# A change to a kernel

A Trainium2 kernel in raw Bass. Each change is traced through the code before it is run; then its result is given, and at the end why.

## The inputs

From the reference program:

~~~python
kernel_name = 'mk_conv_preact_d2_conv_nchw64_c01b0d'
~~~

The reference program's inputs, by name, type and shape:

~~~text
x: float32 [4, 64, 256, 256]
L0_conv_w_hidden: float32 [384, 64]
L0_conv_b_hidden: float32 [384]
L0_conv_w_dw: float32 [384, 3, 3]
L0_conv_b_dw: float32 [384]
L0_conv_w_proj: float32 [64, 128]
L0_conv_b_proj: float32 [64]
L0_conv_ln_w: float32 [128]
L0_conv_ln_b: float32 [128]
L1_conv_w_reduce: float32 [64, 64]
L1_conv_b_reduce: float32 [64]
L1_conv_bn_gamma: float32 [64]
L1_conv_bn_beta: float32 [64]
L1_conv_w_span: float32 [9, 64]
L1_conv_b_span: float32 [9]
L1_conv_w_conv2: float32 [64, 64, 3, 3]
L1_conv_b_conv2: float32 [64]
~~~

## The kernel

This version passes the check below. Parts that the changes do not touch are left out, as marked.

~~~python
from contextlib import ExitStack
import numpy as np
import concourse.bass as bass
from concourse import mybir
ALU = mybir.AluOpType
ACT = mybir.ActivationFunctionType
AX_X = mybir.AxisListType.X
F32 = mybir.dt.float32
F16 = mybir.dt.float16
BF16 = mybir.dt.bfloat16
EXP_AND_LN = 6
RMAX = bass.bass_isa.ReduceOp.max
P = 128
C = 64
W = 256
WP = W + 2
# ... lines 17 to 22 stand in the diff
BN_EPS = 1e-5
WSCALE = 256.0
GCOL = 64
ORDER = [0, 2, 1, 3]
TAPS = [(dr, dc) for dr in (-1, 0, 1) for dc in (-1, 0, 1)]
def strips_of_layer1(strips):
    return (strips + 1 + 3) // 4 * 4
def build_program(nc, A, NI, S):
    NS = NI * S
    ROWS = NS * R
    NG = NS * 4
    NB = NS // 2
# ... lines 35 to 40 stand in the diff
        def sb(name, shape, dt=F32):
            return ctx.enter_context(nc.sbuf_tensor(name, shape, dt))
        def sem(name):
            return ctx.enter_context(nc.semaphore(name))
        bank_pair = [ctx.enter_context(nc.psum_tensor(f"banks{i}", [P, 2, 512], F32)) for i in range(4)]
        bank = [bank_pair[i // 2][:, i % 2, :] for i in range(8)]
        gn_scale = sb("gn_scale", [P, 2, NI])
        gn_bias = sb("gn_bias", [P, 2, NI])
        pair_avg = sb("pair_avg", [P, P])
# ... lines 50 to 58 stand in the diff
        imag_sign = sb("imag_sign", [P, 2])
# ... lines 60 to 80 stand in the diff
            loaded = ph.enter_context(nc.semaphore("weights_loaded"))
            step = ph.enter_context(nc.semaphore("weight_step"))
# ... lines 83 to 98 stand in the diff
                for r0 in range(R + ROWS, Y1R, 18):
                    k = min(18, Y1R - r0)
                    sp.dma_start(y1[:, r0:r0 + k, :], zrow[:, 0:k, :]).then_inc(stored, 16)
                    n += 16
# ... lines 103 to 108 stand in the diff
            @blk.vector
            def _(v):
                count = [0]
                def then(ins):
                    count[0] += 1
# ... lines 114 to 119 stand in the diff
                then(v.tensor_tensor(btap[:], btap[:], bd[:], ALU.add))
                then(v.scalar_tensor_tensor(w_dw[:], w_all[:], -1.0, w_all[:], ALU.mult, ALU.max))
                then(v.tensor_reduce(wmax[:, 0:1], w_dw[:].rearrange("p t o -> p (t o)"), AX_X, ALU.max))
                then(v.scalar_tensor_tensor(bh[:], btap[:], -1.0, btap[:], ALU.mult, ALU.max))
                then(v.tensor_reduce(wmax[:, 3:4], bh[:], AX_X, ALU.max))
# ... lines 125 to 127 left out
                then(v.tensor_scalar(inv_wscale[:], wmax[:, 2:3], 1.0 / WSCALE, None, ALU.mult))
                then(v.reciprocal(wmax[:, 0:1], inv_wscale[:]))
                then(v.tensor_scalar(w_all[:], w_all[:], wmax[:, 0:1], None, ALU.mult))
                then(v.tensor_copy(w_hi[:], w_all[:]))
                then(v.tensor_tensor(w_dw[:], w_all[:], w_hi[:], ALU.subtract))
                then(v.memset(w_lo_one[:], 0.0))
                then(v.tensor_copy(w_lo_pair[0:C], w_dw[0:C, 0:3, :]))
# ... lines 135 to 143 left out
        def group_norm_params(blk_sems, v, layer, mv, tmp):
            step, asked, answered, count = blk_sems
            def then(ins):
                count[0] += 1
                ins.then_inc(step, 1)
                v.wait_ge(step, count[0])
# ... lines 150 to 158 left out
            v.tensor_scalar(tmp[:, 2, :], tmp[:, 2, :], 0.0, GN_EPS, ALU.max, ALU.add).then_inc(asked, 1)
# ... lines 160 to 167 left out
        with ExitStack() as ph:
            CH = 2 * R
            NC = ROWS // (2 * CH)
            PER = NC // NI
            NST = CH * W // 512
            xc = ph.enter_context(nc.sbuf_tensor("xc", [P, 2, CH * W], F32))
            st = ph.enter_context(nc.sbuf_tensor("st", [P, NC, NST * 6], F32))
            mv = ph.enter_context(nc.sbuf_tensor("mv", [P, NI, 2], F32))
            tmp = ph.enter_context(nc.sbuf_tensor("tmp", [P, 3, NI], F32))
            loaded = [ph.enter_context(nc.semaphore(f"chunk_loaded{i}")) for i in range(2)]
            used = ph.enter_context(nc.semaphore("chunk_used"))
            step = ph.enter_context(nc.semaphore("gn0_step"))
            asked = ph.enter_context(nc.semaphore("gn0_asked"))
            answered = ph.enter_context(nc.semaphore("gn0_answered"))
            blk = ph.enter_context(nc.Block())
            @blk.sync
            def _(sp):
                def load(i, b, first):
                    rows = [1 + (2 * CH) * (i * 2 + b) + CH * h for h in range(2)]
                    if not first:
                        rows = [sp.snap(row) for row in rows]
                        sp.wait_ge(used, i * 2 + b - 1)
                    for h, row in enumerate(rows):
                        sp.dma_start(xc[C * h:C * h + C, b, :].rearrange("p (r w) -> p r w", w=W),
                                     A["x"][:, bass.ds(row, CH), :]).then_inc(loaded[b], 16)
# ... lines 193 to 199 left out
            def _(v):
                with v.Fori(0, NC // 2) as i:
                    for b in range(2):
                        v.wait_ge(loaded[b], i * 32 + 32)
                        for n in range(NST):
                            last = v.bn_stats(st[:, bass.ds(i * 2 + b, 1), 6 * n:6 * n + 6].rearrange("p a k -> p (a k)"),
                                              xc[:, b, 512 * n:512 * n + 512])
                        last.then_inc(used, 1)
                v.wait_ge(used, NC)
                for i in range(NI):
                    last = v.bn_aggr(mv[:, i, :], st[:, PER * i:PER * i + PER, :].rearrange("p a k -> p (a k)"))
                last.then_inc(step, 1)
# ... lines 212 to 227 left out
        with ExitStack() as ph:
            def tsb(name, shape, dt=F32):
                return ph.enter_context(nc.sbuf_tensor(name, shape, dt))
            def tsem(name):
                return ph.enter_context(nc.semaphore(name))
            SL = R + 3
            SLP = R + 4
            xr = [tsb(f"xr{b}", [P, SL, W]) for b in range(2)]
            x_res = [tsb(f"x_res{b}", [P, R, 2 * GCOL]) for b in range(2)]
            xn = tsb("xn", [P, W, SLP])
            hi_all = tsb("hi_all", [P, WP, SLP], F16)
            hl_all = tsb("hl_all", [P, WP, SLP], F16)
            hi_lo = [[tsb(f"hi_lo{b}_{d}", [P, WP, R], F16) for d in range(3)] for b in range(2)]
            hi_pair = [tsb(f"hi_pair{b}", [P, WP, R], F16) for b in range(2)]
            hi_ind = [tsb(f"hi_ind{b}", [P, WP, R], F16) for b in range(2)]
            hi_side = [tsb(f"hi_side{b}", [P, WP, R], F16) for b in range(2)]
            par = [tsb(f"par{b}", [P, 6]) for b in range(2)]
            ind = tsb("ind", [P, W, R], F16)
            qk = tsb("qk", [P, 4, KQ])
            q_re = tsb("q_re", [P, 512])
            q_im = tsb("q_im", [P, 512])
            k_swap = tsb("k_swap", [P, 512])
# ... lines 250 to 261 stand in the diff
            res_loaded = [tsem(f"res_loaded{b}") for b in range(2)]
            ind_loaded = tsem("ind_loaded")
            buffers_zeroed = tsem("buffers_zeroed")
            par_ready = tsem("par_ready")
            xn_made = tsem("xn_made")
            xn_masked = tsem("xn_masked")
            hi_made = tsem("hi_made")
            below_copied = tsem("below_copied")
            low_made = tsem("low_made")
# ... lines 271 to 276 stand in the diff
            q_split = tsem("q_split")
            q_im_ready = tsem("q_im_ready")
            k_read = tsem("k_read")
            u_made = tsem("u_made")
            u_step = tsem("u_step")
            u_summed = tsem("u_summed")
# ... lines 283 to 307 stand in the diff
                    with eng.Fori(1, NB) as i:
                        body(i, False)
# ... lines 310 to 312 left out
            def _(sp):
                def load(row, b):
                    sp.dma_start(xr[b][0:C, 1:SL, :], A["x"][:, bass.ds(row, R + 2), :]).then_inc(x_loaded[b], 16)
                    sp.dma_start(xr[b][C:P, 0:SL - 1, :], A["x"][:, bass.ds(row, R + 2), :]).then_inc(x_loaded[b], 16)
                def load_res(row, b):
                    for h in range(2):
                        sp.dma_start(x_res[b][C * h:C * h + C],
                                     A["x"][:, bass.ds(row, R), 2 * GCOL * h:2 * GCOL * h + 2 * GCOL]).then_inc(res_loaded[b], 16)
                def store(row, b):
                    for h in range(2):
                        sp.dma_start(y1[:, bass.ds(row, R), 2 * GCOL * h:2 * GCOL * h + 2 * GCOL],
                                     ys[b][C * h:C * h + C]).then_inc(y_stored[b], 16)
                def body(i, first):
                    for b in range(2):
                        if not (first and b == 0):
# ... lines 328 to 334 left out
                            sp.wait_ge(pair_ready, pairs_before)
                            load_res(of_res, 1 - b)
                            store(to, 1 - b)
                sp.dma_start(ind[:], A["ind"]).then_inc(ind_loaded, 16)
                sp.wait_ge(buffers_zeroed, 1)
# ... lines 340 to 343 left out
                sp.wait_ge(pair_ready, 2 * NS)
# ... lines 345 to 347 left out
                sp.wait_ge(x_loaded[0], 32 * (NS // 2) + 32)
                sp.wait_ge(res_loaded[0], 32 * (NS // 2) + 32)
# ... lines 350 to 366 stand in the diff
                        pool.wait_ge(stacks_ready, s + 0)
                    c0, c1 = W // 2 * half, W // 2 * half + W // 2
                    nc.gpsimd.tensor_tensor(hl_all[C:P, 1 + c0:1 + c1, 1:SL], xn[C:P, c0:c1, 0:SL - 1],
                                            hi_all[C:P, 1 + c0:1 + c1, 0:SL - 1], ALU.subtract).then_inc(low_made, 1)
                    pool.wait_ge(low_made, s * 2 + (half + 1))
                def imaginary(i, k, any_before):
                    pool.wait_ge(q_im_ready, i * 8 + k)
                    if any_before:
                        pool.wait_ge(u_step, i * 8 + (k - 1))
                    nc.gpsimd.tensor_tensor(u_im[:], q_im[:], k_swap[:], ALU.mult).then_inc(u_made, 1)
                    pool.wait_ge(u_made, i * 8 + k)
                    pool.wait_ge(k_read, i * 8 + k)
                    nc.gpsimd.tensor_tensor(u[:], u[:], u_im[:], ALU.add).then_inc(u_step, 1)
                def less_mean(i, k):
                    pool.wait_ge(means_ready, i * 8 + k)
# ... lines 382 to 418 stand in the diff
                def conv(b, out, tile):
                    n = 0
                    def one(src, dc, w):
                        nonlocal n
                        px = src[:, 16 * tile + dc + 1:16 * tile + dc + 17, :].rearrange("p c r -> p (c r)")
                        r = pe.matmul(out, px, w, start=n == 0, stop=n == 13)
# ... lines 425 to 451 stand in the diff
                    last.then_inc(inv_done, 1)
# ... lines 453 to 460 stand in the diff
                        cg = ORDER[k % 4]
                        if k % 4 == 0:
                            pe.wait_ge(stacks_ready, i * 2 + (b + 1))
                            pe.wait_ge(hi_made, i * 2 + (b + 1))
                        for t in range(4):
                            if t % 2 == 0 and not (first and k == 0):
                                pe.wait_ge(qk_copied, i * 16 + (2 * k - 1 + t // 2))
# ... lines 468 to 482 stand in the diff
                            pe.wait_ge(q_split, i * 8 + k)
                        pe.matmul(b_q[:], dft[:], qk[:, :, 0:P], start=True, stop=True)
                        pe.matmul(b_k[:], dft[:], qk[:, :, P:KQ], start=True, stop=True).then_inc(k_freq, 1)
# ... lines 486 to 499 stand in the diff
                def normed(s, b):
                    act.wait_ge(x_loaded[b], (s - b) * 16 + 32)
                    act.wait_ge(par_ready, s + 1)
# ... lines 503 to 528 stand in the diff
                        act.wait_ge(u_step, i * 8 + (k - 1))
                    act.copy(k_swap[C:P, :], b_k[0:C, :])
                    act.copy(k_swap[0:C, :], b_k[C:P, :]).then_inc(k_swapped, 1)
                    act.activation(q_im[0:C, :], b_q[C:P, :], ACT.Copy, scale=imag_sign[0:C, 0:1])
                    act.activation(q_im[C:P, :], b_q[C:P, :], ACT.Copy, scale=imag_sign[C:P, 1:2]).then_inc(q_im_ready, 1)
                    act.copy(q_re[0:C, :], b_q[0:C, :])
# ... lines 535 to 595 stand in the diff
            def _(v):
# ... lines 597 to 603 stand in the diff
                    v.wait_ge(par_ready, s + 1)
                    for p0, top, bottom in ((0, 1, SL - 1), (C, 0, SL - 2)):
                        for slot, col in ((top, 2), (bottom, 3)):
                            last = v.tensor_scalar(xn[p0:p0 + C, :, slot], xn[p0:p0 + C, :, slot],
                                                   par[b][p0:p0 + C, col:col + 1], None, ALU.mult)
# ... lines 609 to 615 stand in the diff
                        v.tensor_copy(hi_ind[b][C:P, 1:W + 1, 1:R - 1], ind[C:P, :, 1:R - 1])
                    v.wait_ge(hi_made, s + 1)
                    v.tensor_copy(hi_pair[b][:], hi_all[:, :, 1:1 + R])
                    v.tensor_copy(hi_ind[b][0:C], hi_all[0:C, :, 3:3 + R])
# ... lines 620 to 625 stand in the diff
                    v.wait_ge(low_made, s * 2 + 2)
# ... lines 627 to 711 stand in the diff
                params(0, 0)
                params(1, 1)
                masks(0, 0)
                high_stacks(0, 0)
                high_below(0, 0)
                both_stacks(0, 0)
                run(v, body, tail)
        tab1 = sb("tab1", [P, N1 + 2, 10])
        wr = sb("wr", [P, P])
        with ExitStack() as ph:
            def tsb(name, shape, dt=F32):
                return ph.enter_context(nc.sbuf_tensor(name, shape, dt))
            def tsem(name):
                return ph.enter_context(nc.semaphore(name))
# ... lines 726 to 746 left out
            def _(sp):
                for dst, name in ((wr[:], "w_reduceT"), (half_avg[:], "half_avg"), (vecs[:], "bn_vecs"),
                                  (tab1[:], "tab1")):
                    sp.dma_start(dst, A[name]).then_inc(w_loaded, 16)
                def load(i, b, first):
                    rows = [(i * 4 + b) * R + (R + 4 * h) for h in range(2)]
                    if not first:
                        rows = [sp.snap(row) for row in rows]
# ... lines 755 to 769 left out
            def _(pe):
# ... lines 771 to 774 left out
                pe.matmul(bank[1][:, 0:NI], wr[:], gn_bias[:, 1, :], start=True, stop=True).then_inc(answered, 1)
                def products(img, j, b, first):
                    i = img * (NQ // NI) + j
                    pe.wait_ge(y_loaded[b], i * 32 + 32)
                    for h in range(2):
                        bk = 2 + 2 * (b % 2) + h
                        if not (first and b < 2):
                            pe.wait_ge(r_read, i * 8 + (2 * b + h - 3))
                        last = pe.matmul(bank[bk][:], wrs[:, img, :], yc[b][:, 2 * h:2 * h + 2, :].rearrange("p r w -> p (r w)"),
                                         start=True, stop=True)
                        last.then_inc(r_made, 1)
# ... lines 786 to 797 left out
            def _(v):
                PERI = 2 * NS // NI
                for i in range(NI):
                    last = v.bn_aggr(mv[:, i, :], y_stats[:, PERI * i:PERI * i + PERI, :].rearrange("p a k -> p (a k)"))
# ... lines 802 to 806 left out
                for i in range(NI):
                    last = v.tensor_scalar(wrs[:, i, :], wr[:], gn_scale[:, 1, i:i + 1], None, ALU.mult)
# ... lines 809 to 816 left out
                for i in range(NI):
                    last = v.bn_aggr(rmv[:, i, :], rst[:, S * i:S * i + S, :].rearrange("p a k -> p (a k)"))
# ... lines 819 to 847 left out
        with ExitStack() as ph:
            def tsb(name, shape, dt=F32):
                return ph.enter_context(nc.sbuf_tensor(name, shape, dt))
            def tsem(name):
                return ph.enter_context(nc.semaphore(name))
# ... lines 853 to 896 left out
            log_ready = tsem("log_ready")
# ... lines 898 to 1056 left out
                def edge_rows(i, k):
                    b, masks = (k - 1) % 2, par[(k - 1) % 4][:, 8:10]
                    act.wait_ge(z_written, i * 4 + k)
                    act.activation(z[1 - b][:, 0, 1:W + 1], z[b][:, 4, 1:W + 1], ACT.Copy, scale=masks[:, 0:1]).then_inc(row_copied, 1)
                    act.wait_ge(row_copied, i * 4 + k)
                    act.activation(z[b][:, 4, 1:W + 1], z[b][:, 4, 1:W + 1], ACT.Copy, scale=masks[:, 1:2]).then_inc(z_ready, 1)
# ... lines 1063 to 1192 left out
    row, patch, col = m % 8, m // 64, m // 8 % 8
# ... lines 1194 to 1201 left out
    for f, (pt, u, w, kind) in enumerate(slots):
# ... lines 1203 to 1227 left out
    b_sel = np.zeros((P, 2))
# ... lines 1229 to 1233 left out
    for part in range(2):
        for t, (dr, dc) in enumerate(TAPS):
# ... lines 1236 to 1249 left out
def kernel(**inputs):
# ... lines 1251 to 1254 left out
    NI, _, H, _ = x.shape
    S = H // R
# ... lines 1257 to 1262 left out
    taps = g["L0_conv_w_dw"][:KQ].reshape(KQ, 9).T
# ... lines 1264 to 1267 left out
    rows = np.zeros((P, KQ), x.dtype)
    b_rows, d_rows = rows.copy(), rows.copy()
    for part in range(2):
        p0 = C + 9 * part
# ... lines 1272 to 1281 left out
    for part in (0, 64, 96):
# ... lines 1283 to 1291 left out
    for dc in range(3):
# ... lines 1293 to 1302 left out
    A, feeds = {}, {}
    for name, a in arrays.items():
        feeds[f"in_{name}_dram"] = a
        A[name] = nc.dram_tensor(f"in_{name}_dram", a.shape, mybir.dt.from_np(a.dtype), kind="ExternalInput").ap()
# ... lines 1307 to 1311 left out
~~~

## The check

Each version is built for the chip and then run in the instruction-level simulator with its race detector on. The run must end, and the outputs must be finite and agree with the reference within bounds. A version can fail by a data race, a semaphore race, a deadlock, NaN or inf, wrong values, a read of memory that it has not written, or a refusal by the build. The simulator fills memory that was never written with NaN and refuses most reads of bytes that still belong to an earlier tile. The race detector takes semaphore waits and drains, with what follows from them, as order. Queue order serves between TensorE's matmuls and transposes, except in the row-tile case below; on another engine it does not order a compute instruction's write after an earlier compute instruction's read, whatever the distance. It also counts as data races, when nothing orders them, two engines on one PSUM bank and 32-partition quadrant, reads included; two matmuls from different row tiles of one tiling mode into one bank and quadrant; and two Pool instructions in which different Q7 cores both read or both write the same 16 partitions, the cores being counted from each operand's start partition. A wait on an engine's compute instruction covers its earlier compute instructions. Most reads of SBUF or PSUM bytes last written under another tensor's name are refused, padding included.

## Change 1, to the kernel above

~~~diff
--- before.py
+++ after.py
@@ -17,6 +17,7 @@
 PATCH = 8
 R = 8
 KQ = 4 * C
+KV = KQ + P
 XTRA = 9
 GN_EPS = 1e-5
 LN_EPS = 1e-5
@@ -35,6 +36,7 @@
     N1 = strips_of_layer1(NS)
     Y1R = R * (N1 + 1) + 10
     y1 = nc.dram_tensor("y1_scratch", (C, Y1R, W), F32, kind="Internal").ap()
+    v_rows = nc.dram_tensor("v_rows_scratch", (11, P), F32, kind="Internal").ap()
     y1_by_parity = y1.rearrange("c (r two) w -> c two r w", two=2)
     out_by_parity = A["out"].rearrange("c (r two) w -> c two r w", two=2)
     with ExitStack() as ctx:
@@ -50,9 +52,9 @@
         bn_alpha = sb("bn_alpha", [P, 1])
         bn_shift = sb("bn_shift", [P, 1])
         small = sb("small", [P, 64])
-        w_hi = sb("w_hi", [P, 9, KQ], F16)
-        w_lo_pair = sb("w_lo_pair", [P, 3, KQ], F16)
-        w_lo_one = sb("w_lo_one", [P, 2, KQ], F16)
+        w_hi = sb("w_hi", [P, 9, KV], F16)
+        w_lo_pair = sb("w_lo_pair", [P, 3, KV], F16)
+        w_lo_one = sb("w_lo_one", [P, 2, KV], F16)
         inv_wscale = sb("inv_wscale", [P, 1])
         dft = sb("dft", [P, P])
         idft = sb("idft", [P, P])
@@ -60,21 +62,21 @@
         mean_w = sb("mean_w", [P, P])
         ln_wb = sb("ln_wb", [P, 2])
         proj_w = sb("proj_w", [P, C])
-        v_hidden = sb("v_hidden", [C, P])
-        v_vecs = sb("v_vecs", [P, 11])
+        proj_scale = sb("proj_scale", [P, C])
+        proj_shift = sb("proj_shift", [P, C])
         b_proj = sb("b_proj", [P, 1])
         tab0 = sb("tab0", [P, NS + 2, 6])
         with ExitStack() as ph:
             def tsb(name, shape, dt=F32):
                 return ph.enter_context(nc.sbuf_tensor(name, shape, dt))
-            wh = tsb("wh", [P, KQ])
-            w_dw = tsb("w_dw", [P, 9, KQ])
-            w_all = tsb("w_all", [P, 9, KQ])
-            bh = tsb("bh", [P, KQ])
-            bdw = tsb("bdw", [P, KQ])
-            bd = tsb("bd", [P, KQ])
-            btap = tsb("btap", [P, KQ])
-            b_hi = tsb("b_hi", [P, KQ], F16)
+            wh = tsb("wh", [P, KV])
+            w_dw = tsb("w_dw", [P, 9, KV])
+            w_all = tsb("w_all", [P, 9, KV])
+            bh = tsb("bh", [P, KV])
+            bdw = tsb("bdw", [P, KV])
+            bd = tsb("bd", [P, KV])
+            btap = tsb("btap", [P, KV])
+            b_hi = tsb("b_hi", [P, KV], F16)
             b_sel = tsb("b_sel", [P, 2])
             zrow = tsb("zrow", [C, 18, W])
             wmax = tsb("wmax", [P, 4])
@@ -83,16 +85,30 @@
             maxed = ph.enter_context(nc.semaphore("weight_max"))
             zeroed = ph.enter_context(nc.semaphore("zeros_made"))
             stored = ph.enter_context(nc.semaphore("zeros_stored"))
+            turned = ph.enter_context(nc.semaphore("v_rows_turned"))
+            v_loaded = ph.enter_context(nc.semaphore("v_rows_loaded"))
+            v_cleared = ph.enter_context(nc.semaphore("v_rows_cleared"))
             blk = ph.enter_context(nc.Block())
-            loads = [(wh[:], "wh"), (w_dw[:], "w_dw"), (bh[:], "b_hidden_rows"), (bdw[:], "w_dw_rows"),
-                     (bd[:], "b_dw_rows"), (b_sel[:], "b_sel"), (ln_wb[:], "ln_wb"), (proj_w[:], "w_projT"),
-                     (v_hidden[:], "v_hiddenT"), (v_vecs[:], "v_vecs"),
+            loads = [(wh[:, 0:KQ], "wh"), (w_dw[:, :, 0:KQ], "w_dw"), (bh[:, 0:KQ], "b_hidden_rows"),
+                     (bdw[:, 0:KQ], "w_dw_rows"), (bd[:, 0:KQ], "b_dw_rows"),
+                     (b_sel[:], "b_sel"), (ln_wb[:], "ln_wb"), (proj_w[:], "w_projT"),
+                     (wh[0:C, KQ:KV], "v_hiddenT"), (wh[C:P, KQ:KV], "v_hiddenT"),
                      (dft[:], "dft"), (idft[:], "idft"), (imag_sign[:], "imag_sign"),
                      (mean_w[:], "mean_w"), (b_proj[:], "b_proj"), (tab0[:], "tab0"), (pair_avg[:], "pair_avg")]
             @blk.sync
             def _(sp):
+                with nc.allow_non_contiguous_dma(reason="eleven short rows, once"):
+                    sp.dma_start(v_rows.rearrange("k p -> p k"), A["v_vecs"]).then_inc(turned, 16)
                 for dst, name in loads:
                     sp.dma_start(dst, A[name]).then_inc(loaded, 16)
+                sp.wait_ge(turned, 16)
+                sp.dma_start(w_dw[:, :, KQ:KV], v_rows[0:9].partition_broadcast(P)).then_inc(v_loaded, 16)
+                sp.wait_ge(v_cleared, 1)
+                for part in range(2):
+                    p0 = C + 9 * part
+                    sp.dma_start(bdw[p0:p0 + 9, KQ:KV], v_rows[0:9]).then_inc(v_loaded, 16)
+                    sp.dma_start(bh[p0:p0 + 9, KQ:KV], v_rows[9].partition_broadcast(9)).then_inc(v_loaded, 16)
+                    sp.dma_start(bd[p0 + 4:p0 + 5, KQ:KV], v_rows[10:11]).then_inc(v_loaded, 16)
                 sp.wait_ge(zeroed, 1)
                 sp.dma_start(y1[:, 0:R, :], zrow[:, 0:R, :]).then_inc(stored, 16)
                 n = 16
@@ -103,6 +119,9 @@
                 sp.wait_ge(stored, n)
             @blk.gpsimd
             def _(pool):
+                for t in (bh, bdw, bd):
+                    last = nc.gpsimd.memset(t[:, KQ:KV], 0.0)
+                last.then_inc(v_cleared, 1)
                 nc.gpsimd.memset(zrow[:], 0.0).then_inc(zeroed, 1)
                 pool.wait_ge(maxed, 1)
                 nc.gpsimd.partition_all_reduce(wmax[:, 2:3], wmax[:, 1:2], P, RMAX).then_inc(maxed, 1)
@@ -114,6 +133,9 @@
                     ins.then_inc(step, 1)
                     v.wait_ge(step, count[0])
                 v.wait_ge(loaded, 16 * len(loads))
+                v.wait_ge(v_loaded, 16 * 7)
+                then(v.tensor_scalar(proj_scale[:], proj_w[:], ln_wb[:, 0:1], None, ALU.mult))
+                then(v.tensor_scalar(proj_shift[:], proj_w[:], ln_wb[:, 1:2], None, ALU.mult))
                 for t in range(9):
                     then(v.tensor_tensor(w_all[:, t, :], w_dw[:, t, :], wh[:], ALU.mult))
                 then(v.tensor_tensor(btap[:], bh[:], bdw[:], ALU.mult))
@@ -250,12 +272,11 @@
             u = tsb("u", [P, 512])
             u_im = tsb("u_im", [P, 512])
             u_mean = tsb("u_mean", [P, 4])
-            hv = [tsb(f"hv{b}", [P, WP, R + 2]) for b in range(2)]
             v_s = [tsb(f"v_s{i}", [P, 512]) for i in range(4)]
+            w_v = [tsb(f"w_v{i}", [P, 512]) for i in range(4)]
+            sq = [tsb(f"sq{i}", [P, 512]) for i in range(2)]
+            rs = tsb("rs", [P, 512])
             t_n = tsb("t_n", [P, 512])
-            w_v = [tsb(f"w_v{i}", [P, 512]) for i in range(4)]
-            sq = tsb("sq", [P, 512])
-            rs = tsb("rs", [P, 512])
             eps = tsb("eps", [P, 1])
             ys = [tsb(f"ys{b}", [P, R, 2 * GCOL]) for b in range(2)]
             x_loaded = [tsem(f"x_loaded{b}") for b in range(2)]
@@ -271,6 +292,8 @@
             stacks_ready = tsem("stacks_ready")
             qk_conv = tsem("qk_conv")
             qk_copied = tsem("qk_copied")
+            v_conv = tsem("v_conv")
+            v_copied = tsem("v_copied")
             k_freq = tsem("k_freq")
             k_swapped = tsem("k_swapped")
             q_copied = tsem("q_copied")
@@ -283,25 +306,18 @@
             means_ready = tsem("means_ready")
             u_ready = tsem("u_ready")
             inv_done = tsem("inv_done")
-            h_done = tsem("h_done")
-            h_copied = tsem("h_copied")
-            h_ready = tsem("h_ready")
-            v_begun = tsem("v_begun")
-            tap_step = tsem("tap_step")
             sq_ready = tsem("sq_ready")
+            w_ready = tsem("w_ready")
             var_done = tsem("var_done")
             log_ready = tsem("log0_ready")
             rs_ready = tsem("rs_ready")
-            t_ready = tsem("t_ready")
-            affine_ready = tsem("affine_ready")
-            w_ready = tsem("w_ready")
             fin_done = tsem("fin_done")
             fin_read = tsem("fin_read")
+            fin_step = tsem("fin_step")
             pair_ready = tsem("pair_ready")
             y_stored = [tsem(f"y_stored{b}") for b in range(2)]
             blk = ph.enter_context(nc.Block())
-            b_qk, b_h, b_q, b_k, b_o, b_var, b_y = (bank[0], bank[1]), bank[2], bank[3], bank[4], bank[5], bank[6], bank[7]
-            CHUNKS = {0: (), 1: ((0, 0), (1, 2), (2, 3)), 2: ((3, 0), (4, 2), (5, 3)), 3: ((6, 2), (7, 3))}
+            b_qk, b_v, b_q, b_k, b_o, b_var, b_y = (bank[0], bank[1]), bank[2], bank[3], bank[4], bank[5], bank[6], bank[7]
             def run(eng, body, tail=None):
                 body(0, True)
                 if NB > 1:
@@ -350,17 +366,9 @@
             @blk.gpsimd
             def _(pool):
                 nc.gpsimd.memset(eps[:], LN_EPS)
-                for t in xr + [xn, hi_all, hl_all] + hi_ind + hi_side + hv:
+                for t in xr + [xn, hi_all, hl_all] + hi_ind + hi_side:
                     last = nc.gpsimd.memset(t[:], 0.0)
                 last.then_inc(buffers_zeroed, 1)
-                def edge_rows(i, strip, first_chunk, chunks):
-                    pool.wait_ge(h_copied, i * 16 + (8 * strip + first_chunk + chunks))
-                    cols = slice(1 + 32 * first_chunk, 1 + 32 * (first_chunk + chunks))
-                    for slot, col in ((0, 2), (R + 1, 3)):
-                        rows = hv[strip % 2][:, cols, slot]
-                        last = nc.gpsimd.tensor_tensor(rows, rows, par[strip % 2][:, col:col + 1].to_broadcast([P, 32 * chunks]),
-                                                       ALU.mult)
-                    last.then_inc(h_ready, 1)
                 def low_parts(s, half):
                     pool.wait_ge(hi_made, s + 1)
                     if not isinstance(s, int) or s >= 1:
@@ -382,37 +390,23 @@
                     u4 = u[:].rearrange("p (t c) -> p t c", t=4)
                     nc.gpsimd.tensor_tensor(u4, u4, u_mean[:].unsqueeze(2).to_broadcast([P, 4, P]), ALU.subtract)\
                         .then_inc(u_ready, 1)
-                def times_v(i, k, ring_used):
-                    pool.wait_ge(affine_ready, i * 8 + (k - 1))
-                    pool.wait_ge(tap_step, i * 64 + 8 * (k - 1))
-                    if ring_used:
-                        pool.wait_ge(fin_done, i * 4 + (k - 6) // 2 + 1)
-                    nc.gpsimd.tensor_tensor(w_v[(k - 2) % 4][:], t_n[:], v_s[(k - 2) % 4][:], ALU.mult).then_inc(w_ready, 1)
                 def body(i, first):
                     for k in range(8):
                         if k % 4 == 2:
-                            pool.wait_ge(h_ready, i * 6 + (3 * (k // 4) + 4))
+                            pool.wait_ge(u_ready, i * 8 + (k - 1))
                             low_parts(i * 2 + (k // 4 + 1), 0)
                         if not (first and k == 0):
                             imaginary(i, k, not (first and k == 1))
                             less_mean(i, k)
-                        if not (first and k < 2):
-                            times_v(i, k, not (first and k < 6))
                         if k % 4 == 2:
-                            pool.wait_ge(w_ready, i * 8 + (k - 1))
+                            pool.wait_ge(u_ready, i * 8 + k)
                             low_parts(i * 2 + (k // 4 + 1), 1)
-                        if k % 4:
-                            edge_rows(i, k // 4 + 1, CHUNKS[k % 4][0][0], len(CHUNKS[k % 4]))
                 def tail():
                     imaginary(NB, 0, True)
                     less_mean(NB, 0)
-                    times_v(NB, 0, True)
-                    times_v(NB, 1, True)
+                pool.wait_ge(xn_masked, 1)
                 for half in range(2):
                     low_parts(0, half)
-                pool.wait_ge(par_ready, 1)
-                for k in range(1, 4):
-                    edge_rows(0, 0, CHUNKS[k][0][0], len(CHUNKS[k]))
                 run(pool, body, tail)
             @blk.tensor
             def _(pe):
@@ -425,27 +419,37 @@
                         n += 1
                         return r
                     for t, (dr, dc) in enumerate(TAPS):
-                        one(hi_lo[b][dr + 1], dc, w_hi[:, t, :])
+                        one(hi_lo[b][dr + 1], dc, w_hi[:, t, 0:KQ])
                     for j, dc in enumerate((-1, 0, 1)):
-                        one(hi_pair[b], dc, w_lo_pair[:, j, :])
-                    one(hi_side[b], -1, w_lo_one[:, 0, :])
-                    return one(hi_ind[b], 0, w_lo_one[:, 1, :])
-                def hidden(i, strip, chunk, before):
-                    if before:
-                        pe.wait_ge(h_copied, i * 16 + (8 * strip + chunk))
-                    pe.matmul(b_h[:, 0:320], v_hidden[:], xn[0:C, 32 * chunk:32 * chunk + 32, 1:R + 3],
-                              start=True, stop=True).then_inc(h_done, 1)
-                def project(i, k, any_before):
+                        one(hi_pair[b], dc, w_lo_pair[:, j, 0:KQ])
+                    one(hi_side[b], -1, w_lo_one[:, 0, 0:KQ])
+                    return one(hi_ind[b], 0, w_lo_one[:, 1, 0:KQ])
+                def conv_v(b, cg):
+                    n = 0
+                    def one(src, dc, w):
+                        nonlocal n
+                        px = src[:, GCOL * cg + dc + 1:GCOL * cg + dc + 1 + GCOL, :].rearrange("p c r -> p (c r)")
+                        r = pe.matmul(b_v[:], w, px, start=n == 0, stop=n == 13)
+                        n += 1
+                        return r
+                    for t, (dr, dc) in enumerate(TAPS):
+                        one(hi_lo[b][dr + 1], dc, w_hi[:, t, KQ:KV])
+                    for j, dc in enumerate((-1, 0, 1)):
+                        one(hi_pair[b], dc, w_lo_pair[:, j, KQ:KV])
+                    one(hi_side[b], -1, w_lo_one[:, 0, KQ:KV])
+                    return one(hi_ind[b], 0, w_lo_one[:, 1, KQ:KV])
+                def project(i, k):
+                    pe.wait_ge(log_ready, i * 4 + (k - 2) // 2)
                     pe.wait_ge(w_ready, i * 8 + (k - 2))
-                    if any_before:
-                        pe.wait_ge(fin_read, i * 4 + (k - 4) // 2)
                     for h in range(2):
-                        last = pe.matmul(b_y[C * h:C * h + C, :], proj_w[:], w_v[(k - 4 + h) % 4][:], start=True, stop=True)
+                        pe.matmul(b_var[C * h:C * h + C, :], proj_shift[:], v_s[(k + h) % 4][:], start=True, stop=True)
+                    for h in range(2):
+                        last = pe.matmul(b_y[C * h:C * h + C, :], proj_scale[:], w_v[(k + h) % 4][:], start=True, stop=True)
                     last.then_inc(fin_done, 1)
                 def inverse(i, k, any_before):
                     pe.wait_ge(u_ready, i * 8 + k)
                     if any_before:
-                        pe.wait_ge(t_ready, i * 8 + (k - 1))
+                        pe.wait_ge(w_ready, i * 8 + (k - 1))
                     for t in range(4):
                         px = slice(P * t, P * t + P)
                         last = pe.matmul(b_o[:, px], u[:, px], idft[:], start=True, stop=True)
@@ -453,8 +457,10 @@
                 def variance(i, k, any_before):
                     pe.wait_ge(sq_ready, i * 8 + (k - 1))
                     if any_before:
-                        pe.wait_ge(log_ready, i * 8 + (k - 2))
-                    pe.matmul(b_var[:], mean_w[:], sq[:], start=True, stop=True).then_inc(var_done, 1)
+                        pe.wait_ge(fin_read, i * 4 + (k - 3) // 2)
+                    for h in range(2):
+                        last = pe.matmul(b_var[C * h:C * h + C, :], mean_w[:, 0:C], sq[(k + h + 1) % 2][:], start=True, stop=True)
+                    last.then_inc(var_done, 1)
                 def body(i, first):
                     for k in range(8):
                         b = k // 4
@@ -468,15 +474,13 @@
                             last = conv(b, b_qk[t // 2][:, KQ * (t % 2):KQ * (t % 2) + KQ], 4 * cg + t)
                             if t % 2:
                                 last.then_inc(qk_conv, 1)
-                            if t == 0 and not (first and k < 2):
-                                variance(i, k, not (first and k == 2))
-                            if t == 3 and k % 2 == 0 and not (first and k < 4):
-                                project(i, k, not (first and k < 6))
-                            for chunk, tile in CHUNKS[k % 4]:
-                                if tile == t:
-                                    if chunk == 0:
-                                        pe.wait_ge(xn_masked, i * 2 + (b + 2))
-                                    hidden(i, b + 1, chunk, True)
+                            if t == 1 and k % 2 == 0 and not (first and k < 4):
+                                project(i, k)
+                            if t == 3 and k % 2 and not (first and k < 3):
+                                variance(i, k, not (first and k < 5))
+                        if not (first and k == 0):
+                            pe.wait_ge(v_copied, i * 8 + k)
+                        conv_v(b, cg).then_inc(v_conv, 1)
                         pe.wait_ge(qk_copied, i * 16 + (2 * k + 2))
                         if not (first and k == 0):
                             pe.wait_ge(k_read, i * 8 + k)
@@ -486,14 +490,10 @@
                         if not (first and k == 0):
                             inverse(i, k, not (first and k == 1))
                 def tail():
-                    variance(NB, 0, True)
-                    project(NB, 0, True)
+                    project(NB, 0)
                     inverse(NB, 0, True)
                     variance(NB, 1, True)
-                    project(NB, 2, True)
-                pe.wait_ge(xn_masked, 1)
-                for chunk in range(8):
-                    hidden(0, 0, chunk, chunk > 0)
+                    project(NB, 2)
                 run(pe, body, tail)
             @blk.scalar
             def _(act):
@@ -503,26 +503,22 @@
                     if not isinstance(s, int) or s >= 1:
                         act.wait_ge(stacks_ready, s + 0)
                         act.wait_ge(hi_made, s + 0)
-                        act.wait_ge(h_done, s * 8)
                     act.activation(xn[:, :, 0:SL], xr[b][:].rearrange("p s w -> p w s"), ACT.Identity, bias=par[b][:, 1:2],
                                    scale=par[b][:, 0:1]).then_inc(xn_made, 1)
-                def hidden_copy(i, strip, chunk):
-                    act.wait_ge(h_done, i * 16 + (8 * strip + chunk + 1))
-                    if chunk == 0 and not (isinstance(i, int) and i == 0 and strip < 2):
-                        act.wait_ge(tap_step, i * 64 + 32 * (strip - 1))
-                    act.activation(hv[strip % 2][:, 1 + 32 * chunk:33 + 32 * chunk, :],
-                                   b_h[:, 0:320].rearrange("p (c r) -> p c r", r=R + 2), ACT.Identity,
-                                   bias=v_vecs[:, 9:10]).then_inc(h_copied, 1)
-                def v_begin(i, k, any_before):
-                    b, c0 = ((k - 1) // 4) % 2, GCOL * ORDER[(k - 1) % 4]
-                    act.wait_ge(h_ready, i * 6 + 3 * ((k - 1) // 4 + 1))
-                    if any_before:
-                        act.wait_ge(w_ready, i * 8 + (k - 4))
-                    act.activation(v_s[(k - 1) % 4][:].rearrange("p (c r) -> p c r", r=R), hv[b][:, c0 + 1:c0 + 1 + GCOL, 1:R + 1],
-                                   ACT.Identity, bias=v_vecs[:, 10:11], scale=v_vecs[:, 4:5]).then_inc(v_begun, 1)
                 def high_parts(s):
                     act.wait_ge(xn_masked, s + 1)
                     act.copy(hi_all[:, 1:W + 1, :], xn[:]).then_inc(hi_made, 1)
+                def qk_copy(i, k, h, any_before):
+                    act.wait_ge(qk_conv, i * 16 + (2 * k + h + 1))
+                    if any_before:
+                        act.wait_ge(k_freq, i * 8 + k)
+                    act.activation(qk[:, 2 * h:2 * h + 2, :], b_qk[h][:].rearrange("p (t c) -> p t c", t=2),
+                                   ACT.Copy, scale=inv_wscale[:, 0:1]).then_inc(qk_copied, 1)
+                def v_copy(i, k, ring_used):
+                    act.wait_ge(v_conv, i * 8 + (k + 1))
+                    if ring_used:
+                        act.wait_ge(fin_done, i * 4 + (k - 4) // 2 + 1)
+                    act.activation(v_s[k % 4][:], b_v[:], ACT.Copy, scale=inv_wscale[:, 0:1]).then_inc(v_copied, 1)
                 def freq_copy(i, k, any_before):
                     act.wait_ge(k_freq, i * 8 + k)
                     if any_before:
@@ -535,61 +531,40 @@
                     act.copy(q_re[C:P, :], b_q[0:C, :]).then_inc(q_copied, 1)
                     act.wait_ge(q_copied, i * 8 + k)
                     act.copy(q_re[C:C + 4, :], b_q[C:C + 4, :]).then_inc(q_split, 1)
-                def root(i, k, any_before):
-                    act.wait_ge(var_done, i * 8 + (k - 1))
-                    if any_before:
-                        act.wait_ge(t_ready, i * 8 + (k - 2))
+                def square(i, k, ring_used):
+                    act.wait_ge(inv_done, i * 8 + (k - 1))
+                    if ring_used:
+                        act.wait_ge(var_done, i * 4 + (k - 4) // 2 + 1)
+                    act.activation(sq[k % 2][:], b_o[:], ACT.Square).then_inc(sq_ready, 1)
+                def root(i, k):
+                    act.wait_ge(var_done, i * 4 + (k - 1) // 2)
                     act.activation(rs[:], b_var[:], ACT.Ln, bias=eps[:, 0:1]).then_inc(log_ready, 1)
-                    act.wait_ge(log_ready, i * 8 + (k - 1))
+                    act.wait_ge(log_ready, i * 4 + (k - 1) // 2)
                     act.activation(rs[:], rs[:], ACT.Exp, scale=-0.5).then_inc(rs_ready, 1)
-                def affine(i, k):
-                    act.wait_ge(t_ready, i * 8 + (k - 1))
-                    act.activation(t_n[:], t_n[:], ACT.Identity, bias=ln_wb[:, 1:2], scale=ln_wb[:, 0:1]).then_inc(affine_ready, 1)
-                def square(i, k, any_before):
-                    act.wait_ge(inv_done, i * 8 + k)
-                    if any_before:
-                        act.wait_ge(var_done, i * 8 + (k - 1))
-                    act.activation(sq[:], b_o[:], ACT.Square).then_inc(sq_ready, 1)
                 def body(i, first):
                     for k in range(8):
                         if not (first and k == 0):
-                            v_begin(i, k, not (first and k < 5))
                             freq_copy(i, k, not (first and k == 1))
-                        if len(CHUNKS[k % 4]) == 3:
-                            hidden_copy(i, k // 4 + 1, CHUNKS[k % 4][0][0])
                         if not (first and k < 2):
-                            root(i, k, not (first and k == 2))
+                            square(i, k, not (first and k < 4))
                         for h in range(2):
-                            act.wait_ge(qk_conv, i * 16 + (2 * k + h + 1))
-                            if not (first and k == 0):
-                                act.wait_ge(k_freq, i * 8 + k)
-                            act.activation(qk[:, 2 * h:2 * h + 2, :], b_qk[h][:].rearrange("p (t c) -> p t c", t=2),
-                                           ACT.Copy, scale=inv_wscale[:, 0:1]).then_inc(qk_copied, 1)
-                            if k % 4:
-                                hidden_copy(i, k // 4 + 1, CHUNKS[k % 4][h - 2][0])
+                            qk_copy(i, k, h, not (first and k == 0))
+                        if k % 2 and not (first and k < 3):
+                            root(i, k)
                         if k % 4 == 0:
                             normed(i * 2 + (k // 4 + 1), (k // 4 + 1) % 2)
                         if k % 4 == 1:
                             high_parts(i * 2 + (k // 4 + 1))
-                        if not (first and k < 2):
-                            affine(i, k)
-                        if not (first and k == 0):
-                            square(i, k, not (first and k == 1))
+                        v_copy(i, k, not (first and k < 4))
                 def tail():
-                    v_begin(NB, 0, True)
                     freq_copy(NB, 0, True)
-                    root(NB, 0, True)
-                    affine(NB, 0)
                     square(NB, 0, True)
-                    root(NB, 1, True)
-                    affine(NB, 1)
+                    square(NB, 1, True)
+                    root(NB, 1)
                 act.add_instruction(mybir.InstLoadActFuncSet(name=nc.get_next_instruction_name(),
                                                              act_func_set_id=EXP_AND_LN, engine=mybir.EngineType.Activation, ins=[], outs=[]))
                 act.wait_ge(buffers_zeroed, 1)
                 normed(0, 0)
-                act.wait_ge(buffers_zeroed, 1)
-                for chunk in range(8):
-                    hidden_copy(0, 0, chunk)
                 high_parts(0)
                 run(act, body, tail)
             @blk.vector
@@ -597,7 +572,6 @@
                 def params(s, b):
                     if not isinstance(s, int) or s >= 2:
                         v.wait_ge(xn_masked, s - 1)
-                        v.wait_ge(h_ready, s * 3 - 3)
                     v.tensor_copy(par[b][:], tab0[:, bass.ds(s, 1), :].rearrange("p a k -> p (a k)")).then_inc(par_ready, 1)
                 def masks(s, b):
                     v.wait_ge(xn_made, s + 1)
@@ -609,7 +583,7 @@
                     last.then_inc(xn_masked, 1)
                 def high_stacks(s, b):
                     if not isinstance(s, int) or s >= 2:
-                        v.wait_ge(qk_conv, s * 8 - 8)
+                        v.wait_ge(v_conv, s * 4 - 4)
                     for row, col in ((0, 4), (R - 1, 5)):
                         v.tensor_scalar(hi_ind[b][C:P, 1:W + 1, row], ind[C:P, :, row], par[b][C:P, col:col + 1], None, ALU.mult)
                     if isinstance(s, int) and s < 2:
@@ -620,6 +594,7 @@
                     v.tensor_copy(hi_side[b][0:C], hi_all[0:C, :, 3:3 + R])
                     v.tensor_copy(hi_side[b][C:P, 0:W, :], hi_all[C:P, 2:W + 2, 2:2 + R])
                 def high_below(s, b):
+                    v.wait_ge(hi_made, s + 1)
                     v.tensor_copy(hl_all[0:C, 1:W + 1, 0:SL], hi_all[0:C, 1:W + 1, 0:SL]).then_inc(below_copied, 1)
                 def both_stacks(s, b):
                     v.wait_ge(below_copied, s + 1)
@@ -627,85 +602,69 @@
                     for d in range(3):
                         last = v.tensor_copy(hi_lo[b][d][:], hl_all[:, :, 1 + d:1 + d + R])
                     last.then_inc(stacks_ready, 1)
-                EARLY = {0: 5, 1: 5, 2: 5, 3: 3}
-                def taps(i, k, some):
-                    b, c0 = ((k - 1) // 4) % 2, GCOL * ORDER[(k - 1) % 4]
-                    v3 = v_s[(k - 1) % 4][:].rearrange("p (c r) -> p c r", r=R)
-                    for n in some:
-                        t = n if n < 4 else n + 1
-                        dr, dc = TAPS[t]
-                        if n == 0:
-                            v.wait_ge(v_begun, i * 8 + k)
-                        else:
-                            v.wait_ge(tap_step, i * 64 + (8 * (k - 1) + n))
-                        v.scalar_tensor_tensor(v3, hv[b][:, c0 + dc + 1:c0 + dc + 1 + GCOL, dr + 1:dr + 1 + R],
-                                               v_vecs[:, t:t + 1], v3, ALU.mult, ALU.add).then_inc(tap_step, 1)
-                def over_std(i, k, any_before):
-                    v.wait_ge(rs_ready, i * 8 + (k - 1))
-                    if any_before:
-                        v.wait_ge(w_ready, i * 8 + (k - 2))
-                    v.tensor_tensor(t_n[:], b_o[:], rs[:], ALU.mult).then_inc(t_ready, 1)
-                def products(i, k, any_before, before_last):
+                def product(i, k, any_before):
                     v.wait_ge(k_swapped, i * 8 + k)
                     v.wait_ge(q_split, i * 8 + k)
                     if any_before:
                         v.wait_ge(inv_done, i * 8 + (k - 1))
                     v.tensor_tensor(u[:], q_re[:], b_k[:], ALU.mult).then_inc(k_read, 1)
-                    n = EARLY[k % 4]
-                    taps(i, k, (n,))
-                    if before_last is not None:
-                        over_std(i, k, before_last)
-                    taps(i, k, (n + 1,))
+                def times_v(i, k, ring_used):
+                    v.wait_ge(sq_ready, i * 8 + (k - 1))
+                    v.wait_ge(v_copied, i * 8 + (k - 1))
+                    if ring_used:
+                        v.wait_ge(fin_done, i * 4 + (k - 6) // 2 + 1)
+                    v.tensor_tensor(w_v[(k - 2) % 4][:], b_o[:], v_s[(k - 2) % 4][:], ALU.mult).then_inc(w_ready, 1)
+                def means(i, k):
                     v.wait_ge(u_step, i * 8 + k)
                     v.tensor_reduce(u_mean[:], u[:].rearrange("p (t c) -> p t c", t=4), AX_X, ALU.add).then_inc(u_summed, 1)
                     v.wait_ge(u_summed, i * 8 + k)
                     v.tensor_scalar(u_mean[:], u_mean[:], 1.0 / P, None, ALU.mult).then_inc(means_ready, 1)
-                    taps(i, k, (n + 2,))
                 def finish(i, k):
                     m = ((k - 4) % 4) // 2
                     sb_ = ((k - 4) // 4) % 2
                     done = i * 4 + (k - 2) // 2
-                    v.wait_ge(fin_done, done)
                     strip_less_2 = i * 2 + ((k - 4) // 4 - 2)
                     if m == 0:
                         v.wait_ge(res_loaded[sb_], (i * 2 + (k - 4) // 4 - sb_) * 16 + 32)
                     if m == 0 and not (isinstance(i, int) and strip_less_2 < 0):
                         v.wait_ge(y_stored[sb_], (strip_less_2 - sb_) * 16 + 32)
-                    y3 = b_y[:].rearrange("p (c r) -> p r c", r=R)
-                    for h in range(2):
-                        rows = slice(C * h, C * h + C)
-                        last = v.scalar_tensor_tensor(ys[sb_][rows, :, GCOL * m:GCOL * m + GCOL], y3[rows], b_proj[rows, 0:1],
-                                                      x_res[sb_][rows, :, GCOL * m:GCOL * m + GCOL], ALU.add, ALU.add)
-                    last.then_inc(fin_read, 1)
+                    v.wait_ge(rs_ready, done)
+                    v.wait_ge(fin_done, done)
+                    out = ys[sb_][:, :, GCOL * m:GCOL * m + GCOL]
+                    v.tensor_tensor(t_n[:], b_y[:], rs[:], ALU.mult)
+                    v.scalar_tensor_tensor(out, b_var[:].rearrange("p (c r) -> p r c", r=R), b_proj[:, 0:1],
+                                           x_res[sb_][:, :, GCOL * m:GCOL * m + GCOL], ALU.add, ALU.add).then_inc(fin_read, 1)
                     v.wait_ge(fin_read, done)
+                    v.tensor_tensor(out, out, t_n[:].rearrange("p (c r) -> p r c", r=R), ALU.add).then_inc(fin_step, 1)
+                    v.wait_ge(fin_step, done)
                     v.bn_stats(y_stats[:, bass.ds(i * 4 + ((k - 2) // 2 - 1), 1), :].rearrange("p a k -> p (a k)"),
-                               ys[sb_][:, :, GCOL * m:GCOL * m + GCOL]).then_inc(pair_ready, 1)
+                               out).then_inc(pair_ready, 1)
                 def body(i, first):
                     for k in range(8):
                         s, b = i * 2 + (k // 4 + 1), (k // 4 + 1) % 2
                         if k % 4 == 3:
                             params(i * 2 + (k // 4 + 2), k // 4)
+                            both_stacks(s, b)
+                        if k % 4 == 2:
+                            high_below(s, b)
+                        if not (first and k == 0):
+                            product(i, k, not (first and k == 1))
+                        if not (first and k < 2):
+                            times_v(i, k, not (first and k < 6))
+                        if not (first and k == 0):
+                            means(i, k)
+                        if k % 2 == 0 and not (first and k < 4):
+                            finish(i, k)
                         if k % 4 == 2:
                             high_stacks(s, b)
-                        if not (first and k == 0):
-                            taps(i, k, range(EARLY[k % 4]))
-                            products(i, k, not (first and k == 1), None if first and k < 2 else not (first and k == 2))
-                        if k % 4 == 2:
-                            high_below(s, b)
-                        if k % 4 == 3:
-                            both_stacks(s, b)
-                        if not (first and k == 0):
-                            taps(i, k, range(EARLY[k % 4] + 3, 8))
-                        if k % 2 == 0 and not (first and k < 4):
-                            finish(i, k)
                         if k % 4 == 0:
                             masks(s, b)
                 def tail():
-                    taps(NB, 0, range(EARLY[0]))
-                    products(NB, 0, True, True)
-                    taps(NB, 0, range(EARLY[0] + 3, 8))
+                    product(NB, 0, True)
+                    times_v(NB, 0, True)
+                    means(NB, 0)
                     finish(NB, 0)
-                    over_std(NB, 1, True)
+                    times_v(NB, 1, True)
                     finish(NB, 2)
                 v.wait_ge(buffers_zeroed, 1)
                 v.wait_ge(ind_loaded, 16)
~~~

### Trace

1. The diff, hunk by hunk.
- `KV = KQ + P` (384). DRAM scratch `v_rows` (11, P).
- `w_hi`, `w_lo_pair`, `w_lo_one` widen to KV. `proj_scale` and `proj_shift` replace `v_hidden` and `v_vecs`.
- Weight block: wider `wh`, `w_dw`, `bh`, `bdw`, `bd`; semaphores `turned`, `v_loaded`, `v_cleared`; Pool memsets.
- Main block: `hv` goes, `sq` becomes two. `v_conv`, `v_copied`, `fin_step` come in; the hidden, tap and affine semaphores go. Bank 2 becomes `b_v`.
- Pool loses `edge_rows` and `times_v`. PE gains `conv_v`, a paired `variance`, and in `project` the `proj_shift` matmuls into `b_var`. ACT gains `v_copy` and a paired `root`. DVE is reordered, with `times_v`, `means` and a new `finish`.

2. Weight loads. `v_loaded` gets 1 + 2·3 = 7 DMAs, and `v.wait_ge(v_loaded, 16 * 7)` wants the full total. `v_rows` is read only after `sp.wait_ge(turned, 16)`. Do the row loads into `bh`, `bdw`, `bd` overlap the memsets? `v_cleared` sits on the third memset and covers the earlier two; the other loads touch columns 0:KQ only. Columns KQ:KV of `wh` are filled for both halves, and those of `w_dw` by a [P, 9, P] broadcast. Every widened input has a writer. Lines 135 to 143, which build the bias rows, are left out.

3. Algebra. The old value was proj((o·rs·g + β)·v). Now `b_y` holds (proj·g)ᵀ(o·v), `b_var` holds (proj·β)ᵀv, and `finish` adds `b_y`·rs + `b_var` + bias + residual. rs depends on pixel only; `mean_w[:, 0:C]` yields 64 rows per h, matching `b_y[C * h:C * h + C]`, provided its columns are equal. `conv_v` gives [channel, 64 columns × 8 rows] = 512 pixels, in the order of `b_o` (t × 128 pixels of 16 columns × 8 rows). The hidden bias enters by taps at C+9·part and `v_vecs` column 10 at the centre row p0+4. The two agree.

4. `b_o` and the `w_v` ring. At k=2 `square` waits inv_done 1 and makes sq_ready 1; `times_v` waits sq_ready 1 and makes w_ready 1; `inverse(0,2)` waits w_ready 1 before overwriting. ACT and DVE reads of bank 5 are thus in series. Slot reuse at k=6: slot 0, group 0, wait fin_done 1, which is project at k=4. For i=1, k=0: slot 2, group 2, fin_done 4+(-3)+1=2, project at k=6. Correct.

5. `v_s` ring. `v_copy(0,4)` overwrites group 0 and waits fin_done 1; `project(0,4)` waited w_ready 2, so `times_v` had read it. i=1, k=1: (-3)//2+1 = -1, value 3, which is project(1,0), the reader of groups 4 and 5. PE's read of `v_s` in `project(k)` follows its wait v_copied k-1, groups to k-2, while it needs k-4 and k-3. Closed by `pe.wait_ge(v_copied, i * 8 + k)`.

6. `sq` and `b_var`. Variance at k=3 uses sq[0] (k=2) and sq[1] (k=3), with sq_ready 2. Square at k=4 and 5 waits var_done 1; i=1, k=2 waits 4, which variance(1,1) makes as its fourth. Variance at k=5 waits fin_read 1 from `finish(0,4)`; i=1, k=1 waits 4-1=3, after finishes at 4, 6 and (1,0). The shift matmul overwrites bank 6 after `pe.wait_ge(log_ready, ...)`.

7. `project` lost its own fin_read wait: can it overwrite `b_y` early? project(0,6) follows variance(0,5) on the same PE queue, which waited fin_read 1. That increment is on the `scalar_tensor_tensor` after the `b_y` read, and covers it. The same chain protects `rs` from the next `Ln`.

8. `finish` on DVE. `t_n` is written, then fin_read is waited before its use; `out` is updated in place, then `v.wait_ge(fin_step, done)` precedes `bn_stats`. The next `t_n` write comes after that wait. Each instruction has at most one PSUM input. Order holds here.

9. Stack reuse. `high_stacks(s)` waits v_conv 4s-4: for s=2 that is 4, all groups of strip 0, and each `conv_v` follows that group's qk convolutions. `both_stacks(s)` comes later on DVE, so `hi_lo[b]` is covered. `high_below` moved before `high_stacks` and carries `v.wait_ge(hi_made, s + 1)`. Its overwrite of `hl_all` after the former `both_stacks` reads is ordered through stacks_ready, `normed`, `masks`, hi_made.

10. `params` lost the h_ready wait. Does its write of `par[b]` race with the read in `high_stacks(s-2)`? `masks(s-1)` waited xn_made s, made by an ACT instruction that waited stacks_ready s-1, after that read. `normed` lost h_done, but PE no longer reads `xn`; Pool's reads reach it through low_made and stacks_ready.

11. Pool core mapping. `low_parts` starts at partition 64, the u operations at 0, so waits are needed both ways. Before half 0 at k=2: u_ready 1, made by `less_mean(0,1)`; at k=6: 5. Before half 1: u_ready 2 or 6. After each half `pool.wait_ge(low_made, ...)` closes it. In the prologue `pool.wait_ge(xn_masked, 1)` follows the full-height memsets through buffers_zeroed.

12. Deadlock, steady even k. PE conv t1 gives qk_conv before `project`, which needs root of k-1 and w_ready k-2, both from earlier bodies. `v_copy` needs conv_v(k), after project(k). Odd k: ACT does `square` before `qk_copy`; variance needs it and finish(k-1), which needs project(k-1). `root` follows qk_copy h=1, which waits for the qk_conv increment of conv t3, and that increment precedes variance. ACT high_parts at k=1 needs DVE masks at k=0, which needs normed at ACT k=0. DVE both_stacks at k=3 needs Pool's half 1 of k=2, needing means of k=2. No circle appears.

13. Tail. fin_done: project(NB,0) gives 4NB-1, project(NB,2) gives 4NB. variance(NB,1) needs sq_ready 8NB: two tail squares supply 8NB-1 and 8NB. times_v(NB,1) makes w_ready 8NB. root(NB,1) waits var_done 4NB. Counts meet.

14. Space. Persistent growth is 2304+768+512+1024-556 = 4052 B per partition. The main block drops 20640 B of `hv` and adds 2048. Later blocks' totals cannot be formed, as their allocations are left out. Each bank still holds at most 512 fp32.

15. Weighing. No race, circle or miscount was found. The riskiest new access is the reuse of `b_var` for the shift product, closed by `pe.wait_ge(log_ready, i * 4 + (k - 2) // 2)` on one side and the fin_read wait in `variance` on the other. The residual risks are the unseen bias lines, the transposing DRAM write and the space of the later blocks. The forecast is a pass.

Verdict before the run: it passes the check (chance of passing: 80 in 100).

### Result

The version passed the check. It also gave the right result on a Trainium2 chip.

## Why change 1 passed

A near version failed with a data race:

~~~text
RaceCondition: Serialization hazard (Pool instruction with Q7 core 4 reading SBUF partitions 64-79 then Pool instruction with Q7 core 0 reading SBUF partitions 64-79): the earlier instruction is Pool instruction #26 and engine Pool is only synchronized with Pool instructions through #25 when the current instruction issues; two Q7 cores both reading, or both writing, the same 16 SBUF partitions at the same time can corrupt data and hang the Pool engine (seen on trn2 hardware). Make the Pool engine wait for the earlier instruction's completion before it issues the current one.
Earlier instruction:
[cut]
~~~

From that version to this one:

~~~diff
--- before.py
+++ after.py
@@ -394,4 +394,5 @@
                     for k in range(8):
                         if k % 4 == 2:
+                            pool.wait_ge(u_ready, i * 8 + (k - 1))
                             low_parts(i * 2 + (k // 4 + 1), 0)
                         if not (first and k == 0):
@@ -399,4 +400,5 @@
                             less_mean(i, k)
                         if k % 4 == 2:
+                            pool.wait_ge(u_ready, i * 8 + k)
                             low_parts(i * 2 + (k // 4 + 1), 1)
                 def tail():
~~~

Pool runs operations from two start partitions. `less_mean` starts at partition 0, so Q7 core 4 serves partitions 64-79; `low_parts` reads `xn[C:P, ...]` and `hi_all[C:P, ...]`, so core 0 serves those same partitions. The change removes `edge_rows` and `times_v`, and with them the old `h_ready` and `w_ready` waits before the two halves.

In their place stand `pool.wait_ge(u_ready, i * 8 + (k - 1))` before half 0 and `pool.wait_ge(u_ready, i * 8 + k)` before half 1: values 1 and 2 at k=2, 5 and 6 at k=6. Each is the completion of the latest `less_mean`. In the other direction `pool.wait_ge(low_made, s * 2 + (half + 1))` closes each half.

The near version lacks exactly those two `u_ready` lines. Its message reports core 4 reading 64-79, then core 0 reading 64-79, with Pool synchronized only through #25 and not #26. The earlier instruction is likely a `less_mean`, since `imaginary`'s two instructions are each followed by order (`u_made`; `u_step` through `means_ready`). The message does not say which half was met.

The rule comes from the message: Pool must wait for the earlier instruction's completion. The Trainium skill's GPSIMD page likewise says consecutive Pool instructions are no barrier between cores.

The trace in hindsight. The forecast was right. Step 11 decided it: it names the start partitions 64 and 0, the values 1, 5, 2 and 6, and the `low_made` wait for the other direction. Step 15 nevertheless ranks the reuse of `b_var` as riskiest; its two waits do close that.

Step 14 is false: "2304+768+512+1024-556 = 4052 B". `proj_scale` and `proj_shift` take 256 B each, 512 together, so the growth is 3540 B. The verdict did not rest on it. Step 5 is also too broad: in the tail PE takes no new `v_copied` wait, so for `project(NB, 2)` its last one, 8NB-1, does not cover group 8NB-1. That read is ordered by `w_ready` 8NB, since `times_v(NB, 1)` waited `v_copied` 8NB.

Steps 2 and 3 leaned on unseen lines: the bias rows of `w_lo_one`, and equal columns in `mean_w`. The result settles both doubts, and those of step 15 on the transposing DRAM write and the later blocks' space. The chip run gave the right result as well.

To carry over. When Pool work is removed from between Pool instructions whose operands start at different partitions, list the waits that went with it, and check in both directions that Pool waits for the earlier instruction's completion before another core touches the same 16 partitions.
